# A change to a kernel

A Trainium2 kernel in raw Bass for eight cores. Each change is traced through the code before it is run; then its result is given, and at the end why.

## The inputs

From the reference program:

~~~python
kernel_name = 'mk_seq_postln_d1_jaxref_4096_555321'
def setup_inputs(seed: int = 0):
    np.random.seed(seed)
    _w = jnp.asarray
    def _L0_attn_setup():
        import jax, jax.numpy as jnp
        import numpy as np
        BLOCK_H = 32
        BLOCK_W = 32
        N_FEAT = 4096
        K_FEAT = 4096
        key = jax.random.key(seed)
        k1, k2, k3 = jax.random.split(key, 3)
        data = jax.random.normal(k1, (4, 1024, K_FEAT), dtype=jnp.float32)
        weight = jax.random.normal(k2, (N_FEAT, K_FEAT), dtype=jnp.float32) * 0.02
        nb, kb = (N_FEAT // BLOCK_H, K_FEAT // BLOCK_W)
        block_pattern = jax.random.randint(k3, (nb, kb), 0, 2, dtype=jnp.int32)
        mask = jnp.repeat(jnp.repeat(block_pattern, BLOCK_H, axis=0), BLOCK_W, axis=1)
        return {'data': data, 'weight': weight, 'mask': mask}
    _L0_attn_in = _L0_attn_setup()
    def _L0_ffn_setup():
        import jax, jax.numpy as jnp
        import numpy as np
        OUT, IN = (4096, 4096)
        PACKED = (OUT * IN + 1) // 2
        def _dequant_weight(weight_packed, scale, zero_point):
            low = (weight_packed & 15).astype(jnp.float32)
            high = (weight_packed >> 4 & 15).astype(jnp.float32)
            unpacked = jnp.stack([low, high], axis=1).reshape(-1)
            w = unpacked[:OUT * IN].reshape(OUT, IN)
            return (w - zero_point) * scale
        key = jax.random.key(seed)
        k1, k2, k3, k4, k5 = jax.random.split(key, 5)
        x = jax.random.normal(k1, (4, 2048, IN), dtype=jnp.float32)
        weight_packed = jax.random.randint(k2, (PACKED,), 0, 256, dtype=jnp.int32)
        scale = jax.random.uniform(k3, (OUT, 1), dtype=jnp.float32) * 0.01 + 0.0001
        zero_point = jax.random.uniform(k4, (OUT, 1), dtype=jnp.float32) * 8.0
        bias = jax.random.normal(k5, (OUT,), dtype=jnp.float32) * 0.02
        return {'x': x, 'weight_packed': weight_packed, 'scale': scale, 'zero_point': zero_point, 'bias': bias}
    _L0_ffn_in = _L0_ffn_setup()
    _d = {
        "L0_attn_data": _L0_attn_in["data"],
        "L0_attn_weight": _L0_attn_in["weight"],
        "L0_attn_mask": _L0_attn_in["mask"],
        "L0_ffn_weight_packed": _L0_ffn_in["weight_packed"],
        "L0_ffn_scale": _L0_ffn_in["scale"],
        "L0_ffn_zero_point": _L0_ffn_in["zero_point"],
        "L0_ffn_bias": _L0_ffn_in["bias"],
    }
    _x0 = _d["L0_attn_data"]
    _d["L0_attn_data"] = jax.random.normal(jax.random.fold_in(jax.random.key(seed), 1), (2, 4096, 4096), dtype=_x0.dtype)
    del _x0
    return _d
~~~

## The kernel

This version passes the check below. Parts that the changes do not touch are left out, as marked.

~~~python
import numpy as np
from contextlib import ExitStack
import concourse.bass as bass
import concourse.mybir as mybir
from concourse.bass_utils import run_bass_kernel_spmd
F32 = mybir.dt.float32
BF16 = mybir.dt.bfloat16
I32 = mybir.dt.int32
AF = mybir.ActivationFunctionType
ALU = mybir.AluOpType
AX = mybir.AxisListType
N_CORES = 8
KAPPA = 0.5 ** 0.5
def build_program(D, SC):
    assert D == 4096 and SC == 1024
    C = 32
    HW = 512
    NV0 = 1
    NCG = 8
    NCH = 8
    nc = bass.Bass("TRN2", target_bir_lowering=False,
                   dynamic_dma_scratch_size=1024)
    t_xk = nc.dram_tensor("xk", [NCG, 128, 4 * SC], F32, kind="ExternalInput")
    t_w0 = nc.dram_tensor("w0", [NCG, 128, 512 * NV0], F32, kind="ExternalInput")
    t_w2 = nc.dram_tensor("w2", [8, 128, 1024], F32, kind="ExternalInput")
    t_w1 = nc.dram_tensor("w1", [C - NV0 - 2, 2, 128, 2048], F32, kind="ExternalInput")
    t_mk = nc.dram_tensor("mk", [C, 2, 128, 2048], I32, kind="ExternalInput")
    t_pk = nc.dram_tensor("pk", [NCH, 8, 64, 2048], I32, kind="ExternalInput")
    t_szb = nc.dram_tensor("szb", [NCH, 3 * HW], F32, kind="ExternalInput")
    t_sh = nc.dram_tensor("sh", [128, 1], I32, kind="ExternalInput")
    t_out = nc.dram_tensor("out", [SC, D], F32, kind="ExternalOutput")
    with ExitStack() as st_:
        E = st_.enter_context
        xbuf = E(nc.sbuf_tensor("xbuf", [128, 2 * C * HW], BF16))
        hbuf = E(nc.sbuf_tensor("hbuf", [128, 2 * C * HW], BF16))
        ring = E(nc.sbuf_tensor("ring", [128, 20480], F32))
        acc = E(nc.sbuf_tensor("acc", [128, 3072], F32))
        ones = E(nc.sbuf_tensor("ones", [128, 128], F32))
        invd = E(nc.sbuf_tensor("invd", [128, 1], F32))
        one1 = E(nc.sbuf_tensor("one1", [128, 1], F32))
        epsk = E(nc.sbuf_tensor("epsk", [128, 1], F32))
        bmr = E(nc.sbuf_tensor("bmr", [128, 2 * 2 * C], F32))
        bm = E(nc.sbuf_tensor("bm", [128, 4 * C], F32))
        shs = E(nc.sbuf_tensor("shs", [128, 1], I32))
        epsc = E(nc.sbuf_tensor("epsc", [128, 1], F32))
        mv1 = E(nc.sbuf_tensor("mv1", [128, 16], F32))
        nv1 = E(nc.sbuf_tensor("nv1", [128, 8], F32))
        rr1 = E(nc.sbuf_tensor("rr1", [128, 8], F32))
        esum = E(nc.sbuf_tensor("esum", [128, 8], F32))
        st2 = E(nc.sbuf_tensor("st2", [128, 128], F32))
        red2 = E(nc.sbuf_tensor("red2", [128, 16], F32))
        mv2 = E(nc.sbuf_tensor("mv2", [128, 16], F32))
        nv2 = E(nc.sbuf_tensor("nv2", [128, 8], F32))
        rr2 = E(nc.sbuf_tensor("rr2", [128, 8], F32))
        nm2 = E(nc.sbuf_tensor("nm2", [128, 8], F32))
        ring_bf = ring.bitcast(BF16)
        ring_i = ring.bitcast(I32)
        hst = hbuf.bitcast(F32)
# ... lines 59 to 61 left out
        ps = [E(nc.psum_tensor("ps%d" % i, [128, HW], F32)) for i in range(8)]
        RB_WM, RB_WR, RB_MR = 0, 32768, 57344
        def f32_at(byte, n):
            return ring[:, byte // 4: byte // 4 + n]
        def i32_at(byte, n):
            return ring_i[:, byte // 4: byte // 4 + n]
        def bf_at(byte, n):
            return ring_bf[:, byte // 2: byte // 2 + n]
        def wm_w(v, c):
            o = 4096 * (v % 4) + 128 * c
            return ring_bf[:, o: o + 128]
        def xt(h, c):
            o = C * HW * h + HW * c
            return xbuf[:, o: o + HW]
        def ht(h, v):
            o = C * HW * h + HW * v
            return hbuf[:, o: o + HW]
        def slab(v):
            return bf_at(RB_WR + 1024 * v, HW) if v < 24 else bf_at(1024 * (v - 24), HW)
        def slab4(k):
            return bf_at(RB_WR + 4096 * k, 4 * HW) if k < 6 else bf_at(4096 * (k - 6), 4 * HW)
        def hct(j, n):
            o = 2 * D * (j // 2) + 2 * HW * n + j % 2
            return bass.AP(xbuf, o, [[2 * C * HW, 128], [2, HW]])
        def x2_cols(j, c0, cn):
            o = 2 * D * (j // 2) + 2 * c0 + j % 2
            return bass.AP(xbuf, o, [[2 * C * HW, 128], [2, cn]])
        def h_tok(h, v, j):
            o = C * HW * h + HW * v + 256 * (j // 2) + j % 2
            return bass.AP(hbuf, o, [[2 * C * HW, 128], [2, 128]])
        def acc_tok(o, j):
            return bass.AP(acc, o + 256 * (j // 2) + j % 2, [[3072, 128], [2, 128]])
        def stg_at(k):
            return 24576 // 4 + 1024 * (k % 2)
        def tmp(t):
            return f32_at(8192 + 2048 * t, HW)
        def fout(j, half):
            b = RB_MR if j % 2 == 0 else 16384
            return f32_at(b + 8192 * half, 2048)
        def out_cols(j, c0, cn):
            return bass.AP(t_out, D * (256 * (j // 2) + j % 2) + c0, [[2 * D, 128], [1, cn]])
        def bcrow(n, r):
            o = 1536 * (n % 2) + HW * r
            return acc[:, o: o + HW]
        def acc_s(h):
            return acc[:, HW * h: HW * (h + 1)]
        def acc_q(h):
            return acc[:, SC + HW * h: SC + HW * (h + 1)]
        def acc_e(h):
            o = 2 * D * h + 3584
            return x_f[:, o: o + HW]
        def acc_e_tok(h, j):
            o = 2 * D * h + 3584 + 256 * (j // 2) + j % 2
            return bass.AP(x_f, o, [[C * HW, 128], [2, 128]])
        def sqb(i):
            return acc[:, 2 * SC + HW * (i % 2): 2 * SC + HW * (i % 2 + 1)]
        def ures(n, j):
            return f32_at(16384 + 2048 * (j % 4), HW) if n < NCH - 1 else tmp(2 + j % 2)
        def tslot(n, j):
            return j % 4 if n < NCH - 1 else j % 2
        def junk(t):
            return bf_at(8192 + 2048 * t, HW)
        def idx(v, h):
            if v < C - 4:
                return 2 * v + h
            return 2 * (C - 4) + 4 * h + (v - (C - 4))
        vh = sorted(((v, h) for v in range(C) for h in range(2)), key=lambda a: idx(*a))
        NWC = NCG + 8 + 2 * (C - NV0 - 2)
        def wchunk(v, j):
            return NCG + 4 * (v - NV0) + j if v < NV0 + 2 else NCG + 8 + 2 * (v - NV0 - 2) + j
        ACT_MASKS = (8, 9)
        def nred(i):
            return i + 1 - sum(1 for k in ACT_MASKS if k <= i)
        def w0_at(g):
            return RB_WR + 2048 * (g % 4)
        def w2_at(j):
            return RB_WR + (8192 + 4096 * j) % 24576
        def wslot(v, j):
            return (2 * (v - NV0 - 2) + j + 2) % 3
        def wturn(v, j):
            return (2 * (v - NV0 - 2) + j) // 3
        def bank1(v, h):
            return (2 * v + h) % 8
        BANK2 = (2, 4, 6, 1, 5, 7, 0, 3)
        def sem(name):
            return E(nc.semaphore(name))
# ... lines 148 to 157 left out
        q_out = [sem("q_out%d" % i) for i in range(4)]
        s_cst = sem("s_constants")
        s_az = sem("s_acc_zeroed")
        s_red = sem("s_mask_reduced")
# ... lines 162 to 166 left out
        s_g1 = sem("s_gemm1")
        s_ev = sem("s_h_evicted")
        s_sq = sem("s_h_squared")
        s_as = sem("s_acc_sum")
        s_aq = sem("s_acc_squares")
        s_mb = sem("s_mean_bcast")
        s_st = sem("s_stats_columns")
        s_sc = sem("s_stats_scaled")
        s_nv = sem("s_negvar1")
        s_ln = sem("s_logvar1")
        s_r = sem("s_rstd1")
        s_cen = sem("s_h_centered")
        s_ea = sem("s_acc_centered")
        s_em = sem("s_centered_cols")
        s_es = sem("s_centered_sum")
# ... lines 182 to 184 left out
        s_cast = sem("s_slab_cast")
        s_slab = sem("s_slab_free")
        s_g2 = sem("s_gemm2")
        s_a, s_b, s_c, s_x2 = sem("s_epi_scaled"), sem("s_epi_zero"), sem("s_epi_res"), sem("s_epi_x2")
        s_q2 = sem("s_squares2")
        s_red2, s_mv2, s_nv2 = sem("s_sums2"), sem("s_means2"), sem("s_negvar2")
        s_ln2, s_r2, s_nm2 = sem("s_logvar2"), sem("s_rstd2"), sem("s_shift2")
        s_fa, s_fv = sem("s_final_scalar"), sem("s_final_vector")
        blk = E(nc.Block())
        @blk.sync
        def _(e):
            def load_mask(i):
                if i - 3 in ACT_MASKS:
                    e.wait_ge(s_ra, 2 * (i - 3 - ACT_MASKS[0]) + 2)
                elif i >= 3:
                    e.wait_ge(s_red, nred(i - 3))
                e.dma_start(out=i32_at(RB_MR + 8192 * (i % 3), 2048),
                            in_=t_mk.ap()[i // 2, i % 2]).then_inc(q_m[i % 3], 16)
            def load_x(g):
                if g >= 4:
                    e.wait_ge(s_xc, g - 3)
                if g < NCG - 1:
                    e.dma_start(out=hst[:, 4096 * (g % 4): 4096 * (g % 4 + 1)],
                                in_=t_xk.ap()[g]).then_inc(q_x[g % 4], 16)
                else:
                    for k in range(4):
                        o = 4096 * (g % 4) + 1024 * k
                        e.dma_start(out=hst[:, o: o + 1024],
                                    in_=t_xk.ap()[g][:, 1024 * k: 1024 * (k + 1)]
                                    ).then_inc(q_xl[k], 16)
            def load_w0(g):
                if g >= 4:
                    e.wait_ge(s_wf, g - 3)
                e.dma_start(out=f32_at(w0_at(g), 512), in_=t_w0.ap()[g]).then_inc(q_w0[g % 4], 16)
            def load_w_quarter(j):
                if j >= 4:
                    e.wait_ge(s_wf, (NCG, NCG, NCG + 1, NCG + 2)[j - 4])
                e.dma_start(out=f32_at(w2_at(j), 1024), in_=t_w2.ap()[j]).then_inc(q_w2[j], 16)
            def load_w(v, j):
                i = 2 * (v - NV0 - 2) + j
                s = wslot(v, j)
                e.wait_ge(s_wf, (NCG + 4, NCG + 6, NCG + 8)[i] if i < 3 else NCG + 8 + i - 2)
                e.dma_start(out=f32_at(RB_WR + 8192 * s, 2048),
                            in_=t_w1.ap()[v - NV0 - 2, j]).then_inc(q_w[s], 16)
            def load_rows(n):
                if n < 2:
                    e.wait_ge(s_st, 2)
                    e.wait_ge(s_mb, 2)
                    e.wait_ge(s_aq, 2 * C)
                else:
                    e.wait_ge(s_x2, 8 * (n - 1))
                e.dma_start(out=acc[:, 1536 * (n % 2): 1536 * (n % 2 + 1)],
                            in_=bass.AP(t_szb, 1536 * n, [[0, 128], [1, 1536]])
                            ).then_inc(q_bc[n % 2], 16)
# ... lines 239 to 283 left out
            for j in range(7):
                for half in range(2):
                    e.wait_ge(s_fv if half == 0 else s_fa, j + 1)
                    e.dma_start(out=out_cols(j, 2048 * half, 2048),
                                in_=fout(j, half)).then_inc(q_out[2 * (j % 2) + half], 16)
# ... lines 289 to 292 left out
            for i in range(4):
                e.wait_ge(q_out[i], 64 if i < 2 else 80)
        @blk.gpsimd
        def _(e):
            e.memset(acc[:, 0: 2 * SC], 0.0).then_inc(s_az, 1)
            e.wait_ge(s_az, 1)
            def add_stats(i):
                v, h = vh[i]
                e.wait_ge(s_ev, i + 1)
                if v > 0:
                    e.wait_ge(s_as, idx(v - 1, h) + 1)
                e.tensor_tensor(acc_s(h), acc_s(h), ht(h, v), ALU.add).then_inc(s_as, 1)
                e.wait_ge(s_sq, i + 1)
                if v > 0:
                    e.wait_ge(s_aq, idx(v - 1, h) + 1)
                e.tensor_tensor(acc_q(h), acc_q(h), sqb(i), ALU.add).then_inc(s_aq, 1)
            def add_centered(h, v):
                e.wait_ge(s_cen, C * h + v + 1)
                if v == 1:
                    e.wait_ge(s_g1, 60 + 4 * h)
                    e.tensor_tensor(acc_e(h), ht(h, 0), ht(h, 1), ALU.add).then_inc(s_ea, 1)
                else:
                    e.wait_ge(s_ea, (C - 1) * h + v - 1)
                    e.tensor_tensor(acc_e(h), acc_e(h), ht(h, v), ALU.add).then_inc(s_ea, 1)
            def scale_zero(n):
                e.wait_ge(q_bc[n % 2], 16 * (n // 2 + 1))
                e.tensor_tensor(bcrow(n, 1), bcrow(n, 1), bcrow(n, 0), ALU.mult).then_inc(s_zs, 1)
            for i in range(2 * C - 4):
                add_stats(i)
            cuts = (1, 6, 11, 12, C)
            for t in range(4):
                add_stats(2 * C - 4 + t)
                for v in range(cuts[t], cuts[t + 1]):
                    add_centered(0, v)
            scale_zero(0)
            for v in range(1, C):
                add_centered(1, v)
            for n in range(1, NCH):
                scale_zero(n)
        @blk.vector
        def _(e):
            def reduce_mask(i):
                e.wait_ge(q_m[i % 3], 16 * (i // 3 + 1))
                src = i32_at(RB_MR + 8192 * (i % 3), 2048).rearrange("p (b n) -> p b n", b=2)
                e.tensor_reduce(bmr[:, 2 * i: 2 * i + 2], src, AX.X, ALU.add).then_inc(s_red, 1)
                e.wait_ge(s_red, nred(i))
                e.tensor_scalar(bm[:, 2 * i: 2 * i + 2], bmr[:, 2 * i: 2 * i + 2],
                                0.0, None, ALU.is_gt).then_inc(s_bm, 1)
            def block_mask(i):
                e.wait_ge(s_ra, 2 * (i - ACT_MASKS[0]) + 2)
                e.tensor_scalar(bm[:, 2 * i: 2 * i + 2], bmr[:, 2 * i: 2 * i + 2],
                                0.0, None, ALU.is_gt).then_inc(s_bm, 1)
            def cast_x(g):
                e.wait_ge(q_x[g % 4], 16 * (g // 4 + 1))
                dst = bass.AP(xbuf, 4 * g * HW,
                              [[2 * C * HW, 128], [HW, 4], [C * HW, 2], [1, HW]])
                src = hst[:, 4096 * (g % 4): 4096 * (g % 4 + 1)].rearrange(
                    "p (c h s) -> p c h s", h=2, s=HW)
                e.tensor_copy(dst, src).then_inc(s_xc, 1)
            def cast_x_last(k):
                e.wait_ge(q_xl[k], 16)
                dst = bass.AP(xbuf, (4 * (NCG - 1) + k) * HW,
                              [[2 * C * HW, 128], [C * HW, 2], [1, HW]])
                o = 4096 * ((NCG - 1) % 4) + 1024 * k
                src = hst[:, o: o + 1024].rearrange("p (h s) -> p h s", s=HW)
                e.tensor_copy(dst, src).then_inc(s_xc, 1)
            def regroup_x(h, q):
                e.wait_ge(s_xc, NCG + 3)
                o = C * HW // 2 * h + 64 * q
                pat = [[C * HW, 128], [1, 64], [HW // 2, C]]
                e.transpose(bass.AP(h_i, o, pat), bass.AP(x_i, o, pat)).then_inc(s_rt, 1)
            def evict(i):
                v, h = vh[i]
                e.wait_ge(s_g1, i + 1)
                e.wait_ge(s_rt, 4 * h + 4)
                e.tensor_tensor(ht(h, v), ps[bank1(v, h)][:, 0:HW], ht(h, v),
                                ALU.add).then_inc(s_ev, 1)
            def unpack(n, k):
                i = 8 * n + k
                e.wait_ge(q_pk[i % 3], 16 * (i // 3 + 1))
                t = i32_at(RB_MR + 8192 * (i % 3), 2048)
                e.tensor_scalar(t, t, shs[:, 0:1], 15, ALU.logical_shift_right,
                                ALU.bitwise_and).then_inc(s_un, 1)
            def center(h, v):
                e.wait_ge(s_mb, h + 1)
                m = ps[3 * h][:, 0:HW]
                if v == 0:
                    e.wait_ge(s_as, 60 + 4 * h)
                    e.wait_ge(s_sq, 60 + 4 * h)
                e.scalar_tensor_tensor(ht(h, v), ht(h, v), KAPPA, m, ALU.mult,
                                       ALU.subtract).then_inc(s_cen, 1)
            def turn_h(n, h):
                k = 2 * n + h
                e.wait_ge(s_cen, C * h + 4 * n + 4)
                if k < 2:
                    e.wait_ge(s_g1, 2 * C)
                else:
                    e.wait_ge(q_tr[k - 2], 256)
                e.transpose(bass.AP(ring_i, stg_at(k), [[20480, 128], [32, 4], [128, 8], [1, 32]]),
                            bass.AP(h_i, C * HW // 2 * h + HW // 2 * 4 * n,
                                    [[C * HW, 128], [256, 4], [32, 8], [1, 32]])
                            ).then_inc(s_tp, 1)
            def stats1(h):
                b = ps[2] if h == 0 else ps[5]
                e.wait_ge(s_st, h + 1)
                e.tensor_copy(mv1[:, 8 * h: 8 * h + 8], b[:, 0:8]).then_inc(s_sc, 1)
                e.wait_ge(s_sc, 3 * h + 1)
                e.tensor_tensor(nv1[:, 4 * h: 4 * h + 4], mv1[:, 8 * h: 8 * h + 4],
                                mv1[:, 8 * h: 8 * h + 4], ALU.mult).then_inc(s_sc, 1)
                e.wait_ge(s_sc, 3 * h + 2)
                e.tensor_tensor(nv1[:, 4 * h: 4 * h + 4], nv1[:, 4 * h: 4 * h + 4],
                                mv1[:, 8 * h + 4: 8 * h + 8], ALU.subtract).then_inc(s_sc, 1)
            def centered_sum(h):
                e.wait_ge(s_em, h + 1)
                b = ps[BANK2[4 * h]]
                e.tensor_copy(esum[:, 4 * h: 4 * h + 4], b[:, 0:4]).then_inc(s_es, 1)
            def epi_scale(n, j):
                i = 8 * n + j
                e.wait_ge(s_g2, i + 1)
                e.wait_ge(q_bc[n % 2], 16 * (n // 2 + 1))
                e.wait_ge(s_r, j // 4 + 1)
                if n == NCH - 1:
                    e.wait_ge(s_q2, 8 * n if j < 2 else i - 1)
                elif i >= 4:
                    e.wait_ge(s_q2, i - 3)
                e.scalar_tensor_tensor(tmp(tslot(n, j)), ps[BANK2[j]][:, 0:HW], rr1[:, j: j + 1],
                                       bcrow(n, 0), ALU.mult, ALU.mult).then_inc(s_a, 1)
            def epi_zero(n, j):
                i = 8 * n + j
                if n == NCH - 1 and j < 2:
                    e.wait_ge(s_q2, 8 * n)
                elif n == NCH - 1:
                    e.wait_ge(s_x2, i - 1)
                elif i >= 4:
                    e.wait_ge(s_x2, i - 3)
                e.wait_ge(s_es, j // 4 + 1)
                e.wait_ge(s_zs, n + 1)
                e.wait_ge(q_tr[2 * n + j // 4], 256)
                e.scalar_tensor_tensor(ures(n, j), bcrow(n, 1), esum[:, j: j + 1], hct(j, n),
                                       ALU.mult, ALU.subtract, reverse1=True).then_inc(s_b, 1)
            def epi_res(n, j):
                e.wait_ge(s_b, 8 * n + j + 1)
                e.wait_ge(s_r, j // 4 + 1)
                e.scalar_tensor_tensor(ures(n, j), ures(n, j), rr1[:, j: j + 1], bcrow(n, 2),
                                       ALU.mult, ALU.add).then_inc(s_c, 1)
            def epi_x2(n, j):
                e.wait_ge(s_a, 8 * n + j + 1)
                e.wait_ge(s_c, 8 * n + j + 1)
                e.scalar_tensor_tensor(hct(j, n), tmp(tslot(n, j)), 1.0, ures(n, j),
                                       ALU.mult, ALU.add,
                                       accum_out=st2[:, 16 * j + n: 16 * j + n + 1]
                                       ).then_inc(s_x2, 1)
            def scale_group(n, g):
                for j in range(4 * g, 4 * g + 4):
                    epi_scale(n, j)
            def residual_group(n, g):
                for j in range(4 * g, 4 * g + 4):
                    epi_zero(n, j)
                for j in range(4 * g, 4 * g + 4):
                    epi_res(n, j)
            def x2_group(n, g):
                for j in range(4 * g, 4 * g + 4):
                    epi_x2(n, j)
            def stats2(j):
                e.wait_ge(s_q2, 8 * 7 + j + 1)
                e.wait_ge(s_x2, 8 * 7 + j + 1)
                e.tensor_reduce(red2[:, 2 * j: 2 * j + 2],
                                st2[:, 16 * j: 16 * j + 16].rearrange("p (k n) -> p k n", k=2),
                                AX.X, ALU.add).then_inc(s_red2, 1)
                e.wait_ge(s_red2, j + 1)
                e.tensor_scalar(mv2[:, 2 * j: 2 * j + 2], red2[:, 2 * j: 2 * j + 2],
                                -1.0 / D, None, ALU.mult).then_inc(s_mv2, 1)
                e.wait_ge(s_mv2, j + 1)
                e.scalar_tensor_tensor(nv2[:, j: j + 1], mv2[:, 2 * j: 2 * j + 1],
                                       mv2[:, 2 * j: 2 * j + 1], mv2[:, 2 * j + 1: 2 * j + 2],
                                       ALU.mult, ALU.add).then_inc(s_nv2, 1)
            def finish_cols(j, c0, cn):
                e.wait_ge(s_r2, j + 1)
                if j == 0:
                    e.wait_ge(s_cast, 64)
                if j >= 2:
                    e.wait_ge(q_out[2 * (j % 2)], 16 * (j // 2))
                e.tensor_scalar(fout(j, 0)[:, c0: c0 + cn], x2_cols(j, c0, cn),
                                mv2[:, 2 * j: 2 * j + 1], rr2[:, j: j + 1],
                                ALU.add, ALU.mult).then_inc(s_fv, 1)
            e.memset(ones[:], KAPPA / D).then_inc(s_cst, 1)
            e.memset(invd[:], 1.0 / D).then_inc(s_cst, 1)
            e.memset(one1[:], 1.0).then_inc(s_cst, 1)
            e.memset(epsk[:], 1e-5 * KAPPA * KAPPA).then_inc(s_cst, 1)
            e.memset(epsc[:], 1e-5).then_inc(s_cst, 1)
            for i in range(2 * NV0):
                reduce_mask(i)
            for g in range(NCG):
                if g == NCG - 1:
                    reduce_mask(2)
                    reduce_mask(3)
                    for k in range(4):
                        cast_x_last(k)
                else:
                    cast_x(g)
            regroup_x(0, 0)
# ... lines 494 to 537 left out
            evict(61)
            unpack(0, 6)
            unpack(0, 7)
            for v in range(9, 18):
                center(0, v)
            evict(62)
            stats1(0)
            for v in range(18, 27):
                center(0, v)
            evict(63)
            for v in range(27, C):
                center(0, v)
            for v in range(C):
                if v == 16:
                    stats1(1)
                center(1, v)
            turn_h(0, 0)
            turn_h(0, 1)
            for n in range(NCH - 1):
                if n > 0:
                    scale_group(n - 1, 1)
# ... lines 559 to 580 left out
                unpack(n + 1, 5)
                unpack(n + 1, 6)
                unpack(n + 1, 7)
            n = NCH - 1
            scale_group(n - 1, 1)
            x2_group(n - 1, 1)
            epi_zero(n, 0)
            epi_res(n, 0)
            for j in range(8):
                epi_scale(n, j)
                epi_x2(n, j)
                if j < 7:
                    epi_zero(n, j + 1)
                stats2(j)
                if j < 7:
                    epi_res(n, j + 1)
# ... lines 597 to 600 left out
        def _(e):
            def mask_w0(cg):
                e.wait_ge(q_w0[cg % 4], 16 * (cg // 4 + 1))
                e.wait_ge(s_bm, 2)
                for b in range(4):
                    src = f32_at(w0_at(cg) + 512 * b, 128).rearrange("p (c n) -> p c n", n=32)
                    dst = bass.AP(ring_bf, 512 * cg + 32 * b, [[40960, 128], [128, 4], [1, 32]])
                    i = e.mul(dst, src, bm[:, b: b + 1])
                i.then_inc(s_wf, 1)
            def mask_quarter(j):
                v = 1 + j // 4
                e.wait_ge(s_bm, 2 * v + 2)
                e.wait_ge(q_w2[j], 16)
                for b in range(4):
                    src = f32_at(w2_at(j) + 1024 * b, 256).rearrange("p (c n) -> p c n", n=32)
                    dst = bass.AP(ring_bf, 4096 + 1024 * j + 32 * b, [[40960, 128], [128, 8], [1, 32]])
                    i = e.mul(dst, src, bm[:, 4 * v + b: 4 * v + b + 1])
                i.then_inc(s_wf, 1)
# ... lines 619 to 632 left out
            def sum_mask(i):
                e.wait_ge(q_m[i % 3], 16 * (i // 3 + 1))
                for b in range(2):
                    o = RB_MR + 8192 * (i % 3) + 4096 * b
                    e.activation(f32_at(o, 1024), i32_at(o, 1024), AF.Copy,
                                 accum_out=bmr[:, 2 * i + b: 2 * i + b + 1]).then_inc(s_ra, 1)
            def square(i):
                v, h = vh[i]
                e.wait_ge(s_ev, i + 1)
                if i >= 2:
                    e.wait_ge(s_aq, i - 1)
                e.activation(sqb(i), ht(h, v), AF.Square).then_inc(s_sq, 1)
            def load_packed(i):
                if i < 3:
                    e.wait_ge(s_red, nred(2 * C - 1))
                else:
                    e.wait_ge(s_cast, i - 2)
                e.dma_start(out=i32_at(RB_MR + 8192 * (i % 3), 2048),
                            in_=bass.AP(t_pk, i * 64 * 2048,
                                        [[2048, 64], [0, 2], [1, 2048]])
                            ).then_inc(q_pk[i % 3], 16)
            def cast(n, k):
                i = 8 * n + k
                e.wait_ge(s_un, i + 1)
                if n == 0:
                    e.wait_ge(s_wf, NWC)
                    if k >= 6:
                        e.wait_ge(s_g1, 61)
                elif k < 7:
                    e.wait_ge(s_slab, 7 * (n - 1) + k + 1)
                else:
                    e.wait_ge(s_g2, 8 * n)
                e.copy(slab4(k), i32_at(RB_MR + 8192 * (i % 3), 2048)).then_inc(s_cast, 1)
                if i + 3 < 8 * NCH:
                    load_packed(i + 3)
            def rstd1(h):
                e.wait_ge(s_sc, 3 * h + 3)
                e.activation(nv1[:, 4 * h: 4 * h + 4], nv1[:, 4 * h: 4 * h + 4], AF.Ln,
                             bias=epsk[:], scale=-KAPPA * KAPPA).then_inc(s_ln, 1)
                e.wait_ge(s_ln, h + 1)
                e.activation(rr1[:, 4 * h: 4 * h + 4], nv1[:, 4 * h: 4 * h + 4], AF.Exp,
                             scale=-0.5).then_inc(s_r, 1)
            def square2(n, j):
                e.wait_ge(s_x2, 8 * n + j + 1)
                e.activation(junk(tslot(n, j)), hct(j, n), AF.Square,
                             accum_out=st2[:, 16 * j + 8 + n: 16 * j + 9 + n]).then_inc(s_q2, 1)
            e.wait_ge(s_cst, 5)
            for cg in range(NCG):
                mask_w0(cg)
            for j in range(8):
                mask_quarter(j)
            mask_w(3)
            sum_mask(8)
            sum_mask(9)
            mask_w(4)
            for u in range(C - 5):
                square(2 * u)
                square(2 * u + 1)
                if u + 5 < C:
                    mask_w(u + 5)
            for i in range(3):
                load_packed(i)
            square(54)
            square(55)
            square(56)
            square(57)
            cast(0, 0)
            square(58)
            cast(0, 1)
            cast(0, 2)
            square(59)
            for k in range(3, 6):
                cast(0, k)
            square(60)
            square(61)
            cast(0, 6)
            cast(0, 7)
            square(62)
            rstd1(0)
            square(63)
            rstd1(1)
            for n in range(NCH - 1):
                if n > 0:
                    for t in range(4):
                        square2(n - 1, 4 + t)
                for k in range(5):
# ... lines 719 to 721 left out
                for k in range(5, 8):
                    cast(n + 1, k)
            for t in range(4):
                square2(NCH - 2, 4 + t)
            def rstd2(j):
                e.wait_ge(s_nv2, j + 1)
                e.activation(nv2[:, j: j + 1], nv2[:, j: j + 1], AF.Ln,
                             bias=epsc[:], scale=-1.0).then_inc(s_ln2, 1)
                e.wait_ge(s_ln2, j + 1)
                e.activation(rr2[:, j: j + 1], nv2[:, j: j + 1], AF.Exp,
                             scale=-0.5).then_inc(s_r2, 1)
                e.wait_ge(s_r2, j + 1)
                e.mul(nm2[:, j: j + 1], rr2[:, j: j + 1],
                      mv2[:, 2 * j: 2 * j + 1]).then_inc(s_nm2, 1)
            def finish_half(j, c0, cn):
                e.wait_ge(s_nm2, j + 1)
                if j == 1:
                    e.wait_ge(q_tr[14], 256)
                    e.wait_ge(q_tr[15], 256)
                if j >= 2:
                    e.wait_ge(q_out[2 * (j % 2) + 1], 16 * (j // 2))
                e.activation(fout(j, 1)[:, c0: c0 + cn], x2_cols(j, 2048 + c0, cn), AF.Identity,
                             bias=nm2[:, j: j + 1], scale=rr2[:, j: j + 1]).then_inc(s_fa, 1)
            for j in range(8):
                square2(NCH - 1, j)
# ... lines 747 to 756 left out
        def _(e):
            def g1(v, c, h):
                i = e.matmul(ps[bank1(v, h)][:, 0:HW], wm_w(v, c), xt(h, c),
                             start=(c == 0), stop=(c == C - 1), skip_group_check=True)
                if c == C - 1:
                    i.then_inc(s_g1, 1)
            def run1(v, h):
                if v >= 4:
                    e.wait_ge(s_ev, idx(v - 4, h) + 1)
                for c in range(C):
                    if h == 0:
                        nc_ = 8 if v < NV0 + 2 else 16
                        if c % nc_ == 0:
                            e.wait_ge(s_wf, wchunk(v, c // nc_) + 1)
                    g1(v, c, h)
            def mean_bcast(h):
                e.wait_ge(s_as, 60 + 4 * h)
                e.matmul(ps[3 * h][:, 0:HW], ones[:], acc_s(h), start=True, stop=True,
                         skip_group_check=True).then_inc(s_mb, 1)
            def stat_cols(h):
                b = ps[2] if h == 0 else ps[5]
                e.wait_ge(s_aq, 60 + 4 * h)
                for k in range(2):
                    for j in range(4):
                        i = e.matmul(b[:, 4 * k + j: 4 * k + j + 1],
                                     acc_tok(SC * k + HW * h, j),
                                     invd[:, 0:1], start=True, stop=True,
                                     skip_group_check=True)
                i.then_inc(s_st, 1)
            def sum_cols(h):
                b = ps[BANK2[4 * h]]
                e.wait_ge(s_ea, (C - 1) * (h + 1))
                e.wait_ge(s_a, 4 * h + 1)
                for j in range(4):
                    i = e.matmul(b[:, j: j + 1], acc_e_tok(h, j),
                                 one1[:], start=True, stop=True, skip_group_check=True)
                i.then_inc(s_em, 1)
            def g2(n, j, v):
                h = j // 4
                i = e.matmul(ps[BANK2[j]][:, 0:HW], h_tok(h, v, j % 4), slab(v),
                             start=(v == 0), stop=(v == C - 1), skip_group_check=True)
                if v == C - 1:
                    i.then_inc(s_g2, 1)
                return i
            def keep_busy(n):
                for t in range(n):
                    e.matmul(ps[7][:, 0:HW], wm_w(0, t % 24), xt(t % 2, t % 24),
                             start=True, stop=True, skip_group_check=True)
            e.wait_ge(s_cst, 5)
            for cg in range(NCG):
                if cg == NCG - 1:
                    keep_busy(16)
                e.wait_ge(s_xc, cg + 1)
                e.wait_ge(s_wf, cg + 1)
                if cg < NCG - 1:
                    for c in range(4 * cg, 4 * cg + 4):
                        for v in range(NV0):
                            for h in range(2):
                                g1(v, c, h)
                else:
                    for c in range(4 * cg, 4 * cg + 4):
                        e.wait_ge(s_xc, NCG + c % 4)
                        for h in range(2):
                            g1(0, c, h)
                        if c < C - 1:
                            keep_busy(5)
            for i in range(2 * NV0, 61):
                run1(*vh[i])
            mean_bcast(0)
            run1(*vh[61])
            stat_cols(0)
            run1(*vh[62])
            run1(*vh[63])
            for n in range(NCH - 1):
                for g in range(2):
                    for v in range(C):
                        if g == 0 and v % 4 == 0:
                            e.wait_ge(s_cast, 8 * n + v // 4 + 1)
                        if n == 0:
                            e.wait_ge(s_cen, C * g + v + 1)
                        for t in range(4):
                            j = 4 * g + t
                            if v == 0:
                                if n > 0:
                                    e.wait_ge(s_a, 8 * (n - 1) + j + 1)
                                    if n == 1 and t == 0:
                                        e.wait_ge(s_es, g + 1)
                                elif g == 0:
                                    e.wait_ge(s_sc, 1)
                                    e.wait_ge(s_ev, 61)
                                else:
                                    e.wait_ge(s_sc, 4)
                                    e.wait_ge(s_ev, 64)
                                    if t == 3:
                                        e.wait_ge(s_cen, 2 * C)
                            i = g2(n, j, v)
                        if g == 1 and v % 4 == 3 and v < C - 1:
                            i.then_inc(s_slab, 1)
                        if n == 0 and g == 0 and v == 5:
                            mean_bcast(1)
                        if n == 0 and g == 0 and v == 9:
                            stat_cols(1)
                        if n == 0 and g == 1 and v == 8:
                            sum_cols(0)
                        if n == 1 and g == 0 and v == 30:
                            sum_cols(1)
            n = NCH - 1
            for j in range(8):
                e.wait_ge(s_a, 8 * (n - 1) + j + 1)
                for v in range(C):
                    if j == 0 and v % 4 == 0:
                        e.wait_ge(s_cast, 8 * n + v // 4 + 1)
                    g2(n, j, v)
    return nc
def host_prepare(D, SC, x, W, mask, packed, scale, zp, bias, n_cores):
    C = 32
# ... lines 873 to 886 left out
    szb = np.ascontiguousarray(
        np.stack([scale.reshape(-1), zp.reshape(-1), bias.reshape(-1)]).reshape(3, 8, 4, 4, 32).transpose(1, 0, 3, 2, 4)
    ).reshape(8, 1536).astype(np.float32, copy=False)
    sh = np.ascontiguousarray(((np.arange(128) % 2) * 4).astype(np.int32).reshape(128, 1))
    shared = dict(w0=w0, w2=w2, w1=w1, mk=mk, pk=pk, szb=szb, sh=sh)
    in_maps = []
    for cix in range(n_cores):
        xT = x[SC * cix: SC * (cix + 1)].T
        m = dict(shared)
        m["xk"] = np.ascontiguousarray(
            xT.reshape(128, 8, 4, SC)[kbp].transpose(1, 0, 2, 3)).reshape(8, 128, 4 * SC)
        in_maps.append(m)
    return in_maps
def kernel(L0_attn_data, L0_attn_weight, L0_attn_mask, L0_ffn_weight_packed,
           L0_ffn_scale, L0_ffn_zero_point, L0_ffn_bias):
    D = L0_attn_weight.shape[0]
    B, S, _ = L0_attn_data.shape
    SC = B * S // N_CORES
    x = np.ascontiguousarray(np.asarray(L0_attn_data, dtype=np.float32).reshape(B * S, D))
    in_maps = host_prepare(
        D, SC, x, np.asarray(L0_attn_weight, np.float32),
        np.asarray(L0_attn_mask), np.asarray(L0_ffn_weight_packed, np.int32),
        np.asarray(L0_ffn_scale, np.float32), np.asarray(L0_ffn_zero_point, np.float32),
# ... lines 910 to 916 left out
~~~

## The check

Each version is built for the chip and then run in the instruction-level simulator with its race detector on. The run must end, and the outputs must be finite and agree with the reference within bounds. A version can fail by a data race, a semaphore race, a deadlock, NaN or inf, wrong values, a read of memory that it has not written, or a refusal by the build. The simulator fills memory that was never written with NaN and refuses most reads of bytes that still belong to an earlier tile. The race detector takes semaphore waits and drains, with what follows from them, as order. Queue order serves between TensorE's matmuls and transposes, except in the row-tile case below; on another engine it does not order a compute instruction's write after an earlier compute instruction's read, whatever the distance. It also counts as data races, when nothing orders them, two engines on one PSUM bank and 32-partition quadrant, reads included; two matmuls from different row tiles of one tiling mode into one bank and quadrant; and two Pool instructions in which different Q7 cores both read or both write the same 16 partitions, the cores being counted from each operand's start partition. A wait on an engine's compute instruction covers its earlier compute instructions. Most reads of SBUF or PSUM bytes last written under another tensor's name are refused, padding included.

## Change 1, to the kernel above

~~~diff
--- before.py
+++ after.py
@@ -42,13 +42,13 @@
         bmr = E(nc.sbuf_tensor("bmr", [128, 2 * 2 * C], F32))
         bm = E(nc.sbuf_tensor("bm", [128, 4 * C], F32))
         shs = E(nc.sbuf_tensor("shs", [128, 1], I32))
-        epsc = E(nc.sbuf_tensor("epsc", [128, 1], F32))
-        mv1 = E(nc.sbuf_tensor("mv1", [128, 16], F32))
         nv1 = E(nc.sbuf_tensor("nv1", [128, 8], F32))
         rr1 = E(nc.sbuf_tensor("rr1", [128, 8], F32))
         esum = E(nc.sbuf_tensor("esum", [128, 8], F32))
         st2 = E(nc.sbuf_tensor("st2", [128, 128], F32))
         red2 = E(nc.sbuf_tensor("red2", [128, 16], F32))
+        mvp = E(nc.sbuf_tensor("mvp", [128, 16], F32))
+        eps7 = E(nc.sbuf_tensor("eps7", [128, 8], F32))
         mv2 = E(nc.sbuf_tensor("mv2", [128, 16], F32))
         nv2 = E(nc.sbuf_tensor("nv2", [128, 8], F32))
         rr2 = E(nc.sbuf_tensor("rr2", [128, 8], F32))
@@ -171,8 +171,9 @@
         s_aq = sem("s_acc_squares")
         s_mb = sem("s_mean_bcast")
         s_st = sem("s_stats_columns")
-        s_sc = sem("s_stats_scaled")
-        s_nv = sem("s_negvar1")
+        s_mc = sem("s_mean_copied")
+        s_ms = sem("s_mean_squared")
+        s_va = sem("s_acc_variance")
         s_ln = sem("s_logvar1")
         s_r = sem("s_rstd1")
         s_cen = sem("s_h_centered")
@@ -188,6 +189,7 @@
         s_a, s_b, s_c, s_x2 = sem("s_epi_scaled"), sem("s_epi_zero"), sem("s_epi_res"), sem("s_epi_x2")
         s_q2 = sem("s_squares2")
         s_red2, s_mv2, s_nv2 = sem("s_sums2"), sem("s_means2"), sem("s_negvar2")
+        s_mvp, s_e7 = sem("s_means2_partial"), sem("s_eps_squares2")
         s_ln2, s_r2, s_nm2 = sem("s_logvar2"), sem("s_rstd2"), sem("s_shift2")
         s_fa, s_fv = sem("s_final_scalar"), sem("s_final_vector")
         blk = E(nc.Block())
@@ -306,6 +308,10 @@
                 if v > 0:
                     e.wait_ge(s_aq, idx(v - 1, h) + 1)
                 e.tensor_tensor(acc_q(h), acc_q(h), sqb(i), ALU.add).then_inc(s_aq, 1)
+            def take_mean_square(h):
+                e.wait_ge(s_ms, h + 1)
+                e.wait_ge(s_aq, 60 + 4 * h)
+                e.tensor_tensor(acc_q(h), acc_q(h), acc_s(h), ALU.subtract).then_inc(s_va, 1)
             def add_centered(h, v):
                 e.wait_ge(s_cen, C * h + v + 1)
                 if v == 1:
@@ -324,6 +330,10 @@
                 add_stats(2 * C - 4 + t)
                 for v in range(cuts[t], cuts[t + 1]):
                     add_centered(0, v)
+                    if v == 13:
+                        take_mean_square(0)
+                    if v == 18:
+                        take_mean_square(1)
             scale_zero(0)
             for v in range(1, C):
                 add_centered(1, v)
@@ -392,16 +402,10 @@
                             bass.AP(h_i, C * HW // 2 * h + HW // 2 * 4 * n,
                                     [[C * HW, 128], [256, 4], [32, 8], [1, 32]])
                             ).then_inc(s_tp, 1)
-            def stats1(h):
-                b = ps[2] if h == 0 else ps[5]
-                e.wait_ge(s_st, h + 1)
-                e.tensor_copy(mv1[:, 8 * h: 8 * h + 8], b[:, 0:8]).then_inc(s_sc, 1)
-                e.wait_ge(s_sc, 3 * h + 1)
-                e.tensor_tensor(nv1[:, 4 * h: 4 * h + 4], mv1[:, 8 * h: 8 * h + 4],
-                                mv1[:, 8 * h: 8 * h + 4], ALU.mult).then_inc(s_sc, 1)
-                e.wait_ge(s_sc, 3 * h + 2)
-                e.tensor_tensor(nv1[:, 4 * h: 4 * h + 4], nv1[:, 4 * h: 4 * h + 4],
-                                mv1[:, 8 * h + 4: 8 * h + 8], ALU.subtract).then_inc(s_sc, 1)
+            def copy_mean(h):
+                e.wait_ge(s_mb, h + 1)
+                e.tensor_scalar(acc_s(h), ps[3 * h][:, 0:HW], 1.0 / KAPPA, None,
+                                ALU.mult).then_inc(s_mc, 1)
             def centered_sum(h):
                 e.wait_ge(s_em, h + 1)
                 b = ps[BANK2[4 * h]]
@@ -453,19 +457,29 @@
             def x2_group(n, g):
                 for j in range(4 * g, 4 * g + 4):
                     epi_x2(n, j)
-            def stats2(j):
-                e.wait_ge(s_q2, 8 * 7 + j + 1)
-                e.wait_ge(s_x2, 8 * 7 + j + 1)
+            def partial2(j):
+                e.wait_ge(s_q2, 8 * 6 + j + 1)
+                e.wait_ge(s_x2, 8 * 6 + j + 1)
                 e.tensor_reduce(red2[:, 2 * j: 2 * j + 2],
-                                st2[:, 16 * j: 16 * j + 16].rearrange("p (k n) -> p k n", k=2),
+                                st2[:, 16 * j: 16 * j + 16].rearrange(
+                                    "p (k n) -> p k n", k=2)[:, :, 0: 7],
                                 AX.X, ALU.add).then_inc(s_red2, 1)
                 e.wait_ge(s_red2, j + 1)
-                e.tensor_scalar(mv2[:, 2 * j: 2 * j + 2], red2[:, 2 * j: 2 * j + 2],
-                                -1.0 / D, None, ALU.mult).then_inc(s_mv2, 1)
+                e.tensor_scalar(mvp[:, 2 * j: 2 * j + 2], red2[:, 2 * j: 2 * j + 2],
+                                -1.0 / D, None, ALU.mult).then_inc(s_mvp, 1)
+                e.wait_ge(s_mvp, j + 1)
+                e.tensor_scalar(eps7[:, j: j + 1], mvp[:, 2 * j + 1: 2 * j + 2],
+                                -1.0, 1e-5, ALU.mult, ALU.add).then_inc(s_e7, 1)
+            def stats2(j):
+                e.wait_ge(s_x2, 8 * 7 + j + 1)
+                e.wait_ge(s_e7, j + 1)
+                e.tensor_scalar(mv2[:, 2 * j: 2 * j + 1], st2[:, 16 * j + 7: 16 * j + 8],
+                                -1.0 / D, mvp[:, 2 * j: 2 * j + 1],
+                                ALU.mult, ALU.add).then_inc(s_mv2, 1)
                 e.wait_ge(s_mv2, j + 1)
                 e.scalar_tensor_tensor(nv2[:, j: j + 1], mv2[:, 2 * j: 2 * j + 1],
-                                       mv2[:, 2 * j: 2 * j + 1], mv2[:, 2 * j + 1: 2 * j + 2],
-                                       ALU.mult, ALU.add).then_inc(s_nv2, 1)
+                                       mv2[:, 2 * j: 2 * j + 1], eps7[:, j: j + 1],
+                                       ALU.mult, ALU.subtract, reverse1=True).then_inc(s_nv2, 1)
             def finish_cols(j, c0, cn):
                 e.wait_ge(s_r2, j + 1)
                 if j == 0:
@@ -479,7 +493,6 @@
             e.memset(invd[:], 1.0 / D).then_inc(s_cst, 1)
             e.memset(one1[:], 1.0).then_inc(s_cst, 1)
             e.memset(epsk[:], 1e-5 * KAPPA * KAPPA).then_inc(s_cst, 1)
-            e.memset(epsc[:], 1e-5).then_inc(s_cst, 1)
             for i in range(2 * NV0):
                 reduce_mask(i)
             for g in range(NCG):
@@ -541,15 +554,15 @@
             for v in range(9, 18):
                 center(0, v)
             evict(62)
-            stats1(0)
+            copy_mean(0)
             for v in range(18, 27):
                 center(0, v)
             evict(63)
             for v in range(27, C):
                 center(0, v)
             for v in range(C):
-                if v == 16:
-                    stats1(1)
+                if v == 2:
+                    copy_mean(1)
                 center(1, v)
             turn_h(0, 0)
             turn_h(0, 1)
@@ -584,6 +597,8 @@
             n = NCH - 1
             scale_group(n - 1, 1)
             x2_group(n - 1, 1)
+            for j in range(8):
+                partial2(j)
             epi_zero(n, 0)
             epi_res(n, 0)
             for j in range(8):
@@ -666,17 +681,21 @@
                 if i + 3 < 8 * NCH:
                     load_packed(i + 3)
             def rstd1(h):
-                e.wait_ge(s_sc, 3 * h + 3)
-                e.activation(nv1[:, 4 * h: 4 * h + 4], nv1[:, 4 * h: 4 * h + 4], AF.Ln,
-                             bias=epsk[:], scale=-KAPPA * KAPPA).then_inc(s_ln, 1)
+                e.wait_ge(s_st, 2)
+                e.activation(nv1[:, 4 * h: 4 * h + 4], ps[5][:, 4 * h: 4 * h + 4], AF.Ln,
+                             bias=epsk[:], scale=KAPPA * KAPPA).then_inc(s_ln, 1)
                 e.wait_ge(s_ln, h + 1)
                 e.activation(rr1[:, 4 * h: 4 * h + 4], nv1[:, 4 * h: 4 * h + 4], AF.Exp,
                              scale=-0.5).then_inc(s_r, 1)
+            def square_mean(h):
+                e.wait_ge(s_mc, h + 1)
+                e.activation(acc_s(h), acc_s(h), AF.Square,
+                             scale=(D / 128.0) ** 0.5).then_inc(s_ms, 1)
             def square2(n, j):
                 e.wait_ge(s_x2, 8 * n + j + 1)
                 e.activation(junk(tslot(n, j)), hct(j, n), AF.Square,
                              accum_out=st2[:, 16 * j + 8 + n: 16 * j + 9 + n]).then_inc(s_q2, 1)
-            e.wait_ge(s_cst, 5)
+            e.wait_ge(s_cst, 4)
             for cg in range(NCG):
                 mask_w0(cg)
             for j in range(8):
@@ -708,8 +727,10 @@
             cast(0, 6)
             cast(0, 7)
             square(62)
+            square(63)
+            square_mean(0)
+            square_mean(1)
             rstd1(0)
-            square(63)
             rstd1(1)
             for n in range(NCH - 1):
                 if n > 0:
@@ -725,10 +746,11 @@
                 square2(NCH - 2, 4 + t)
             def rstd2(j):
                 e.wait_ge(s_nv2, j + 1)
-                e.activation(nv2[:, j: j + 1], nv2[:, j: j + 1], AF.Ln,
-                             bias=epsc[:], scale=-1.0).then_inc(s_ln2, 1)
+                e.wait_ge(s_q2, 8 * 7 + j + 1)
+                e.activation(rr2[:, j: j + 1], st2[:, 16 * j + 15: 16 * j + 16], AF.Ln,
+                             bias=nv2[:, j: j + 1], scale=1.0 / D).then_inc(s_ln2, 1)
                 e.wait_ge(s_ln2, j + 1)
-                e.activation(rr2[:, j: j + 1], nv2[:, j: j + 1], AF.Exp,
+                e.activation(rr2[:, j: j + 1], rr2[:, j: j + 1], AF.Exp,
                              scale=-0.5).then_inc(s_r2, 1)
                 e.wait_ge(s_r2, j + 1)
                 e.mul(nm2[:, j: j + 1], rr2[:, j: j + 1],
@@ -774,14 +796,13 @@
                 e.matmul(ps[3 * h][:, 0:HW], ones[:], acc_s(h), start=True, stop=True,
                          skip_group_check=True).then_inc(s_mb, 1)
             def stat_cols(h):
-                b = ps[2] if h == 0 else ps[5]
-                e.wait_ge(s_aq, 60 + 4 * h)
-                for k in range(2):
-                    for j in range(4):
-                        i = e.matmul(b[:, 4 * k + j: 4 * k + j + 1],
-                                     acc_tok(SC * k + HW * h, j),
-                                     invd[:, 0:1], start=True, stop=True,
-                                     skip_group_check=True)
+                e.wait_ge(s_va, h + 1)
+                e.wait_ge(s_ev, 63)
+                for j in range(4):
+                    i = e.matmul(ps[5][:, 4 * h + j: 4 * h + j + 1],
+                                 acc_tok(SC + HW * h, j),
+                                 invd[:, 0:1], start=True, stop=True,
+                                 skip_group_check=True)
                 i.then_inc(s_st, 1)
             def sum_cols(h):
                 b = ps[BANK2[4 * h]]
@@ -802,7 +823,7 @@
                 for t in range(n):
                     e.matmul(ps[7][:, 0:HW], wm_w(0, t % 24), xt(t % 2, t % 24),
                              start=True, stop=True, skip_group_check=True)
-            e.wait_ge(s_cst, 5)
+            e.wait_ge(s_cst, 4)
             for cg in range(NCG):
                 if cg == NCG - 1:
                     keep_busy(16)
@@ -824,7 +845,6 @@
                 run1(*vh[i])
             mean_bcast(0)
             run1(*vh[61])
-            stat_cols(0)
             run1(*vh[62])
             run1(*vh[63])
             for n in range(NCH - 1):
@@ -842,10 +862,9 @@
                                     if n == 1 and t == 0:
                                         e.wait_ge(s_es, g + 1)
                                 elif g == 0:
-                                    e.wait_ge(s_sc, 1)
                                     e.wait_ge(s_ev, 61)
                                 else:
-                                    e.wait_ge(s_sc, 4)
+                                    e.wait_ge(s_ln, 2)
                                     e.wait_ge(s_ev, 64)
                                     if t == 3:
                                         e.wait_ge(s_cen, 2 * C)
@@ -854,7 +873,9 @@
                             i.then_inc(s_slab, 1)
                         if n == 0 and g == 0 and v == 5:
                             mean_bcast(1)
-                        if n == 0 and g == 0 and v == 9:
+                        if n == 0 and g == 0 and v == 18:
+                            stat_cols(0)
+                        if n == 0 and g == 0 and v == 26:
                             stat_cols(1)
                         if n == 0 and g == 1 and v == 8:
                             sum_cols(0)
~~~

### Trace

1. The diff in order.
 - SBUF: epsc and mv1 go; mvp [128,16] and eps7 [128,8] come.
 - Semaphores: s_sc, s_nv go; s_mc, s_ms, s_va, s_mvp, s_e7 come.
 - Pool: take_mean_square(h) after add_centered(0,13) and (0,18), writing acc_q(h).
 - Vector: stats1 becomes copy_mean (PSUM bank 3h to acc_s(h)); stats2 splits into partial2 and stats2; the epsc memset goes.
 - Scalar: rstd1 reads ps[5]; square_mean is new; rstd2 takes Ln of st2 column 15 with bias nv2; s_cst count 4; square(63) moves ahead.
 - Tensor: stat_cols writes ps[5] only, at v==18 and v==26 of n=0, g=0; s_sc waits change.

2. Semaphore constants. The memsets remaining are ones, invd, one1, epsk, so s_cst reaches 4, and both waits ask 4. s_sc is gone from all printed lines; s_nv had no printed user. Space: 4 + 64 bytes leave, 64 + 32 bytes come, so growth is 28 bytes a partition. The printed tensors give xbuf 65536, hbuf 65536, ring 81920, acc 12288, ones 512, bmr 512, bm 512, st2 512, and small ones under 700: about 228,000 bytes. Against 224 KiB = 229,376 this is near, so the bytes are added.

3. Before: 65536+65536+81920+12288 = 225280; ones, bmr, bm, st2: 512 each = 2048, giving 227328. invd, one1, epsk, shs, epsc: 20; mv1 64; nv1, rr1, esum: 96; red2, mv2: 128; nv2, rr2, nm2: 96. Sum 404, total 227732. The DMA scratch of 1024 gives 228756. If each tensor is padded to 32 bytes: five scalars 160 instead of 20, total 228896. After: four scalars 128, mv1 out, mvp 64 and eps7 32 in: 228896 - 32 - 64 + 96 = 228896. Unpadded it is 228784. Both fit below 229376.

4. The variance mathematics. acc_s(h) holds per-partition sums S_p. ones = KAPPA/D, so the bank holds KAPPA·mean on every partition; copy_mean with 1/KAPPA gives mean m in acc_s. square_mean: (m·sqrt(D/128))² = m²·D/128. acc_q minus this, summed over 128 partitions and times 1/D, gives E[x²] - m². Positive variance; Ln(KAPPA²·var + epsk) matches the former -KAPPA² on a negated variance. Token columns: acc_tok(SC + HW·h, j) is the former k=1 column. rr1 at 4h+j agrees.

5. Who reads acc_s(h) before copy_mean overwrites it? Pool's add at s_as 60+4h and mean_bcast(h) by TensorE. copy_mean waits s_mb ≥ h+1, which follows mean_bcast(h), itself after s_as ≥ 60+4h. For h=0, idx(31,0)=56+3=59, so 60 is the last of h=0; for h=1, 64. Good. The second reader was stat_cols k=0, now removed.

6. square_mean(h) waits s_mc ≥ h+1, in place on acc_s; copy_mean(0) and (1) are both Vector, in order, so counts are single-sourced. take_mean_square(h) waits s_ms ≥ h+1 and s_aq ≥ 60+4h: own-engine write closed. Then stat_cols(h) waits s_va ≥ h+1. take_mean_square(1) at Pool after cuts: v=13 and 18 lie in range(12,32), which is t=3, after add_stats(63). So s_aq 64 is reachable. Both are in t=3.

7. Is acc overwritten early by load_rows? n<2 waits s_st ≥ 2, s_mb ≥ 2, s_aq ≥ 64. Rows of n=0 occupy acc 0:1536, n=1 1536:3072. s_st 2 now follows both stat_cols, after s_va 2, after s_ms 2. Thus all acc reads and writes precede. sqb at 2048..3072 is read by adds within s_aq 64. Good.

8. Deadlock question: a cycle among Tensor v=18, Pool, Scalar, Vector? copy_mean(0) follows evict(62), needing s_g1 63: run1(vh[62]) done. copy_mean(1) follows center(1,0), center(1,1) and needs mean_bcast(1), issued after v=5 of n=0,g=0. g2 at v needs s_cen v+1, s_cast v//4+1. center(0,31) needs only Vector; center(1,0) needs s_mb 2. Mean_bcast(1) waits s_as 64: add_stats(63) is after add_centered(0,v≤11), needing s_cen 12, and evict(63), which sits before center(0,27). Progresses; g2 v=5 needs s_cen 6, s_cast 2.

9. Scalar: square(63) needs s_aq 62, s_ev 64; add_stats(61) follows add_centered(0,1..5)... reachable. add_centered(0,1) waits s_g1 60. square_mean(0), (1) then wait s_mc 2. Before that all casts 0..7 are issued, which need s_un and s_g1 61, available. rstd1(0) waits s_st 2; stat_cols(1) at v=26 waits s_va 2, from Pool after centered 18, s_cen 19; square_mean(1) done. No step needs rstd1. g=1 t=0 waits s_ln 2: rstd1 both Ln done, needs s_st 2 only. Vector meanwhile: turn_h, then scale work on s_r; scale_group(0) needs s_g2, later. No cycle.

10. Bank 5. BANK2[4]=5, so g=1 j=4 overwrites ps[5]; s_ln ≥ 2 covers both Ln reads. Before stat_cols: bank 5 last used by bank1 with (2v+h)%8=5: v=30,h=1, index 56+4+2=62, evicted at s_ev 63; the wait is s_ev 63. BANK2 for g=0 are 2,4,6,1: none is 5. A remaining question is stat_cols(1) writing ps[5] while Scalar reads h=0's columns: rstd1 waits s_st 2 for both h. Each matmul has start=True with disjoint columns and no accumulation, so the cleared bits lose nothing. Good.

11. Bank 3 for copy_mean(1) versus g=1: BANK2[7]=3, t==3 waits s_cen 64, after copy_mean(1), earlier on Vector. Bank 0 is BANK2[6], t=2: its readers center(0,*) and copy_mean(0) are covered by s_cen, whose wait for g=1, v=0 is ≥ 33, and center(1,0) follows copy_mean(0) on Vector. Bank 2, j=0: its former stats reader is gone. Occupants are h=0, v%4=1: v=29, index 57, s_ev 58 ≤ 61. Bank 4: v=30,h=0, index 58; 6: v=31,h=0, index 59; 1: v=28,h=1, index 60, s_ev 61. Bank 7: v=31,h=1, ev 64. Fine.

12. Same-bank question: Vector center(1) reads bank 3 while copy_mean also does, same engine. mean_bcast(1) writes bank 3: occupant v=29,h=1, index 61; s_as 64 follows s_ev 64. Bank 0 likewise: mean_bcast(0) waits s_as 60, whose chain includes s_ev 57+. Occupant v=28,h=0, index 56. Good.

13. center(0,0)'s s_sq waits concern hbuf reads: h=1 needs s_sq 64, now delivered before square_mean. square(63) does not wait for center(1). Good; previously rstd1(0) sat in front.

14. partial2: st2 columns 0..6 and 8..14 of j; s_q2 ≥ 48+j+1, s_x2 likewise. It runs after x2_group(6,1); square2(6,4..7) is issued by Scalar before rstd2 work, after casts. epi_scale(7,j<2) already waits s_q2 56. eps7 = -mvp_odd + 1e-5 = sumsq/D + eps. nv2 = eps7 - mv2², from reverse1: operand minus product, as epi_zero uses it. rr2 = Ln(st2col15/D + nv2): full variance + eps. mv2 even = -(partial + last)/D. Correct; nv2's s_q2 dependency moved to rstd2's s_q2 ≥ 57+j, which is an own-engine accumulator wait. Is mv2's odd column read anywhere printed? finish_cols and nm2 read even only.

15. stats2 reads st2 column 16j+7, written by epi_x2(7,j), s_x2 waited; mvp through s_e7, which follows s_mvp. Two scalars: an immediate and a [P,1] pointer, permitted form as unpack. rr2 column is first written by Ln, then Exp after s_ln2 j+1. nv2 is read as bias, SBUF pointer.

16. Pool cores: take_mean_square uses all 128 partitions, neighbours add_centered touch x_f and hbuf; same core-to-partition mapping. scale_zero reads acc rows after DMA. Pool reads SBUF only.

17. One range: acc_e uses xbuf, untouched. The hidden scalar and vector lines might still name epsc or s_sc, but no printed line shows it. Riskiest access: g2 on bank 5 after Ln, closed by `e.wait_ge(s_ln, 2)`; next, the acc reuse closed by s_st 2. The forecast is a pass.

Verdict before the run: it passes the check (chance of passing: 82 in 100).

### Result

The version passed the check.

## Why change 1 passed

A near version failed with a data race:

~~~text
PsumBankConflict: PSUM bank conflict (core 0): PE WRITE(ps5) and the earlier Activation READ(ps5) both use PSUM bank 5, partitions 0-31, and nothing orders them: the earlier instruction is Activation instruction #386 and engine PE is only synchronized with Activation instructions through #385.
Prior Instruction I-3887 : ACT Activation out=[dt.float32@nv1_set:[[8, 128], [1, 4]]] in=[dt.float32@ps5_set:[[512, 128], [1, 4]], dt.float32@epsk_set:[[1, 128], [1, 1]], 0.5000000000000001, 0] func=ActivationFunctionType.Ln  update:S[s_logvar1]++1
[cut]
~~~

From that version to this one:

~~~diff
--- before.py
+++ after.py
@@ -329,9 +329,9 @@
             for t in range(4):
                 add_stats(2 * C - 4 + t)
-                if t == 1:
-                    take_mean_square(0)
                 for v in range(cuts[t], cuts[t + 1]):
                     add_centered(0, v)
-                    if v == 20:
+                    if v == 13:
+                        take_mean_square(0)
+                    if v == 18:
                         take_mean_square(1)
             scale_zero(0)
@@ -682,5 +682,5 @@
                     load_packed(i + 3)
             def rstd1(h):
-                e.wait_ge(s_st, h + 1)
+                e.wait_ge(s_st, 2)
                 e.activation(nv1[:, 4 * h: 4 * h + 4], ps[5][:, 4 * h: 4 * h + 4], AF.Ln,
                              bias=epsk[:], scale=KAPPA * KAPPA).then_inc(s_ln, 1)
@@ -874,7 +874,7 @@
                         if n == 0 and g == 0 and v == 5:
                             mean_bcast(1)
-                        if n == 0 and g == 0 and v == 12:
+                        if n == 0 and g == 0 and v == 18:
                             stat_cols(0)
-                        if n == 0 and g == 0 and v == 24:
+                        if n == 0 and g == 0 and v == 26:
                             stat_cols(1)
                         if n == 0 and g == 1 and v == 8:
~~~

The change puts both halves' variance columns in one PSUM bank: `ps[5][:, 4 * h + j: 4 * h + j + 1]`. TensorE writes the h=0 columns in `stat_cols(0)` and the h=1 columns in `stat_cols(1)`, while ScalarE's Ln in `rstd1(h)` reads that same bank. Disjoint columns do not help. By the check's rule, and by the Trainium skill's page on PSUM, two engines on one bank and 32-partition quadrant conflict whatever the columns.

The line that holds it is `e.wait_ge(s_st, 2)` in `rstd1`. No Ln starts before the last matmul of `stat_cols(1)` has completed. The next TensorE write to bank 5, `g2` with j=4, is held by `e.wait_ge(s_ln, 2)`, after both Ln reads.

The near version had `e.wait_ge(s_st, h + 1)`, so the Ln of h=0 could start after `stat_cols(0)` alone. Nothing then ordered it against the writes of `stat_cols(1)`. The message names the pair of engines: a PE WRITE(ps5) after an Activation READ(ps5), the reader being an Ln on four columns with `s_logvar1`. The PE instruction is not named; it is likely the first matmul of `stat_cols(1)`. The moved `v` values and Pool positions differ too, but add no order between Ln and that write.

On a chip. No chip run of this version is shown, and a pass in the simulator leaves that open.

The trace in hindsight. Step 10 decided it: it asked whether `stat_cols(1)` can write ps[5] during the h=0 read and closed it with the `s_st` 2 wait. It then offered disjoint columns and "the cleared bits lose nothing", which concerns accumulation, not the bank conflict.

In step 8 the counts hold: with `cuts = (1, 6, 11, 12, C)`, the loops before `add_stats(63)` cover v = 1 to 11, so the last of them needs s_cen 12, and `evict(62)` needs s_g1 63.

Step 17 left hidden uses of epsc or s_sc open; the pass settles that none breaks the build.

To carry over. When a change packs two groups' small matmul outputs into one PSUM bank and 32-partition quadrant, check that the other engine's read of the first group waits for the last group's write, or the last group's write for that read, and that the bank's next writer waits for the last read.
